# Reversed hot-table order for later lookup groups, and lookups, grams and MLP stages issued two blocks at a time

A Trainium2 kernel in raw Bass, reviewed for correctness before it was run.

## The reference

~~~python
import numpy as np
import jax
import jax.numpy as jnp
def _softmax(x, axis=-1):
    return jax.nn.softmax(x, axis=axis)
def _gelu(x):
    return jax.nn.gelu(x, approximate=True)
def _silu(x):
    return jax.nn.silu(x)
def _sigmoid(x):
    return jax.nn.sigmoid(x)
def _layernorm(x, axis=-1, eps=1e-05):
    m = jnp.mean(x, axis=axis, keepdims=True)
    v = jnp.var(x, axis=axis, keepdims=True)
    return (x - m) / jnp.sqrt(v + eps)
def _scatter_add(tgt, idx, src, axis=0):
    return tgt.at[idx].add(src)
def _segment_sum(src, seg, n):
    return jax.ops.segment_sum(src, seg, n)
kernel_name = 'mk_dlrm_tower_d1_rec_r8_b8615d'
def setup_inputs(seed: int=0):
    np.random.seed(seed)
    _w = jnp.asarray
    def _rec_inputs():
        import jax
        import jax.numpy as jnp
        _tk = jax.random.key(seed)
        ids = jnp.stack([jax.random.randint(jax.random.fold_in(_tk, 200 + f), (2048,), 0, v, jnp.int32) for f, v in enumerate([1250, 12500, 1250, 12500, 125000, 1250, 1000, 1250, 12500, 1250, 12500, 12500, 1250, 12500, 1000, 12500, 12500, 1000, 1250, 1250, 1000, 1000, 1250, 1250, 1250, 1250])], axis=1)
        tbl_0 = 0.05 * jax.random.normal(jax.random.fold_in(_tk, 500 + 0), (1250, 128), jnp.float32)
        tbl_1 = 0.05 * jax.random.normal(jax.random.fold_in(_tk, 500 + 1), (12500, 128), jnp.float32)
        tbl_2 = 0.05 * jax.random.normal(jax.random.fold_in(_tk, 500 + 2), (1250, 128), jnp.float32)
        tbl_3 = 0.05 * jax.random.normal(jax.random.fold_in(_tk, 500 + 3), (12500, 128), jnp.float32)
        tbl_4 = 0.05 * jax.random.normal(jax.random.fold_in(_tk, 500 + 4), (125000, 128), jnp.float32)
        tbl_5 = 0.05 * jax.random.normal(jax.random.fold_in(_tk, 500 + 5), (1250, 128), jnp.float32)
        tbl_6 = 0.05 * jax.random.normal(jax.random.fold_in(_tk, 500 + 6), (1000, 128), jnp.float32)
        tbl_7 = 0.05 * jax.random.normal(jax.random.fold_in(_tk, 500 + 7), (1250, 128), jnp.float32)
        tbl_8 = 0.05 * jax.random.normal(jax.random.fold_in(_tk, 500 + 8), (12500, 128), jnp.float32)
        tbl_9 = 0.05 * jax.random.normal(jax.random.fold_in(_tk, 500 + 9), (1250, 128), jnp.float32)
        tbl_10 = 0.05 * jax.random.normal(jax.random.fold_in(_tk, 500 + 10), (12500, 128), jnp.float32)
        tbl_11 = 0.05 * jax.random.normal(jax.random.fold_in(_tk, 500 + 11), (12500, 128), jnp.float32)
        tbl_12 = 0.05 * jax.random.normal(jax.random.fold_in(_tk, 500 + 12), (1250, 128), jnp.float32)
        tbl_13 = 0.05 * jax.random.normal(jax.random.fold_in(_tk, 500 + 13), (12500, 128), jnp.float32)
        tbl_14 = 0.05 * jax.random.normal(jax.random.fold_in(_tk, 500 + 14), (1000, 128), jnp.float32)
        tbl_15 = 0.05 * jax.random.normal(jax.random.fold_in(_tk, 500 + 15), (12500, 128), jnp.float32)
        tbl_16 = 0.05 * jax.random.normal(jax.random.fold_in(_tk, 500 + 16), (12500, 128), jnp.float32)
        tbl_17 = 0.05 * jax.random.normal(jax.random.fold_in(_tk, 500 + 17), (1000, 128), jnp.float32)
        tbl_18 = 0.05 * jax.random.normal(jax.random.fold_in(_tk, 500 + 18), (1250, 128), jnp.float32)
        tbl_19 = 0.05 * jax.random.normal(jax.random.fold_in(_tk, 500 + 19), (1250, 128), jnp.float32)
        tbl_20 = 0.05 * jax.random.normal(jax.random.fold_in(_tk, 500 + 20), (1000, 128), jnp.float32)
        tbl_21 = 0.05 * jax.random.normal(jax.random.fold_in(_tk, 500 + 21), (1000, 128), jnp.float32)
        tbl_22 = 0.05 * jax.random.normal(jax.random.fold_in(_tk, 500 + 22), (1250, 128), jnp.float32)
        tbl_23 = 0.05 * jax.random.normal(jax.random.fold_in(_tk, 500 + 23), (1250, 128), jnp.float32)
        tbl_24 = 0.05 * jax.random.normal(jax.random.fold_in(_tk, 500 + 24), (1250, 128), jnp.float32)
        tbl_25 = 0.05 * jax.random.normal(jax.random.fold_in(_tk, 500 + 25), (1250, 128), jnp.float32)
        _rk = jax.random.fold_in(_tk, 7)
        r_bottom_output = -0.000520686 + 1.00062 * jax.random.normal(jax.random.fold_in(_rk, 101), (2048, 128), jnp.float32)
        W_top1 = 0.0456912 * jax.random.normal(jax.random.fold_in(_tk, 801), (479, 512), jnp.float32)
        W_top2 = 0.0441942 * jax.random.normal(jax.random.fold_in(_tk, 802), (512, 256), jnp.float32)
        W_top3 = 0.0625 * jax.random.normal(jax.random.fold_in(_tk, 803), (256, 1), jnp.float32)
        b_top1 = jnp.zeros((512,), jnp.float32)
        b_top2 = jnp.zeros((256,), jnp.float32)
        return (r_bottom_output, ids, tbl_0, tbl_1, tbl_2, tbl_3, tbl_4, tbl_5, tbl_6, tbl_7, tbl_8, tbl_9, tbl_10, tbl_11, tbl_12, tbl_13, tbl_14, tbl_15, tbl_16, tbl_17, tbl_18, tbl_19, tbl_20, tbl_21, tbl_22, tbl_23, tbl_24, tbl_25, W_top1, b_top1, W_top2, b_top2, W_top3)
    r_bottom_output, ids, tbl_0, tbl_1, tbl_2, tbl_3, tbl_4, tbl_5, tbl_6, tbl_7, tbl_8, tbl_9, tbl_10, tbl_11, tbl_12, tbl_13, tbl_14, tbl_15, tbl_16, tbl_17, tbl_18, tbl_19, tbl_20, tbl_21, tbl_22, tbl_23, tbl_24, tbl_25, W_top1, b_top1, W_top2, b_top2, W_top3 = _rec_inputs()
    def _L0_rec_setup():
        import jax, jax.numpy as jnp
        import numpy as np
        NUM_FEATURES = 27
        _TRIU_I, _TRIU_J = np.triu_indices(NUM_FEATURES, k=1)
        key = jax.random.key(seed)
        k1, k2 = jax.random.split(key)
        bottom_output = jax.random.normal(k1, (2048, 128), dtype=jnp.float32)
        embeddings = jax.random.normal(k2, (2048, 26, 128), dtype=jnp.float32)
        return {'bottom_output': bottom_output, 'embeddings': embeddings}
    _L0_rec_all = _L0_rec_setup()
    _L0_rec_in = {k: v for k, v in _L0_rec_all.items() if k in ()}
    del _L0_rec_all
    return {'r_bottom_output': r_bottom_output, 'ids': ids, 'tbl_0': tbl_0, 'tbl_1': tbl_1, 'tbl_2': tbl_2, 'tbl_3': tbl_3, 'tbl_4': tbl_4, 'tbl_5': tbl_5, 'tbl_6': tbl_6, 'tbl_7': tbl_7, 'tbl_8': tbl_8, 'tbl_9': tbl_9, 'tbl_10': tbl_10, 'tbl_11': tbl_11, 'tbl_12': tbl_12, 'tbl_13': tbl_13, 'tbl_14': tbl_14, 'tbl_15': tbl_15, 'tbl_16': tbl_16, 'tbl_17': tbl_17, 'tbl_18': tbl_18, 'tbl_19': tbl_19, 'tbl_20': tbl_20, 'tbl_21': tbl_21, 'tbl_22': tbl_22, 'tbl_23': tbl_23, 'tbl_24': tbl_24, 'tbl_25': tbl_25, 'W_top1': W_top1, 'b_top1': b_top1, 'W_top2': W_top2, 'b_top2': b_top2, 'W_top3': W_top3}
def reference(r_bottom_output, ids, tbl_0, tbl_1, tbl_2, tbl_3, tbl_4, tbl_5, tbl_6, tbl_7, tbl_8, tbl_9, tbl_10, tbl_11, tbl_12, tbl_13, tbl_14, tbl_15, tbl_16, tbl_17, tbl_18, tbl_19, tbl_20, tbl_21, tbl_22, tbl_23, tbl_24, tbl_25, W_top1, b_top1, W_top2, b_top2, W_top3):
    import jax
    import jax.numpy as jnp
    def _L0_rec_ref(bottom_output, embeddings):
        import jax, jax.numpy as jnp
        import numpy as np
        NUM_FEATURES = 27
        _TRIU_I, _TRIU_J = np.triu_indices(NUM_FEATURES, k=1)
        all_emb = jnp.concatenate([bottom_output[:, None, :], embeddings], axis=1)
        gram = jnp.einsum('bfd,bgd->bfg', all_emb, all_emb)
        return gram[:, _TRIU_I, _TRIU_J]
    e = jnp.stack([tbl_0[ids[:, 0]], tbl_1[ids[:, 1]], tbl_2[ids[:, 2]], tbl_3[ids[:, 3]], tbl_4[ids[:, 4]], tbl_5[ids[:, 5]], tbl_6[ids[:, 6]], tbl_7[ids[:, 7]], tbl_8[ids[:, 8]], tbl_9[ids[:, 9]], tbl_10[ids[:, 10]], tbl_11[ids[:, 11]], tbl_12[ids[:, 12]], tbl_13[ids[:, 13]], tbl_14[ids[:, 14]], tbl_15[ids[:, 15]], tbl_16[ids[:, 16]], tbl_17[ids[:, 17]], tbl_18[ids[:, 18]], tbl_19[ids[:, 19]], tbl_20[ids[:, 20]], tbl_21[ids[:, 21]], tbl_22[ids[:, 22]], tbl_23[ids[:, 23]], tbl_24[ids[:, 24]], tbl_25[ids[:, 25]]], axis=1)
    z = _L0_rec_ref(r_bottom_output, e)
    z = z.reshape(z.shape[0], -1)
    h = jnp.concatenate([z, r_bottom_output], axis=1)
    h = jnp.maximum(h @ W_top1 + b_top1, 0.0)
    h = jnp.maximum(h @ W_top2 + b_top2, 0.0)
    y = h @ W_top3
    return y
_drawn_inputs = setup_inputs
def setup_inputs(seed=0):
    import zlib
    import numpy as np
    out = dict(_drawn_inputs(seed))
    spreads = {'b_top1': (0.0, 0.1), 'b_top2': (0.0, 0.1)}
    factors = {}
    for name, (base, spread) in spreads.items():
        noise = np.random.default_rng([zlib.crc32(name.encode()), seed]).standard_normal(out[name].shape)
        drawn = base * np.exp(spread * noise) if base else spread * noise
        out[name] = jnp.asarray(drawn.astype(out[name].dtype))
    for name, factor in factors.items():
        out[name] = (out[name] * factor).astype(out[name].dtype)
    return out
~~~

## The kernel before

This version passed the check below.

Parts that the change does not touch are left out, as marked.

~~~python
import concourse.bass as bass
import numpy as np
from concourse import mybir
from contextlib import ExitStack
P = 128
BATCH = 2048
TILES = BATCH // P
D = 128
TABLES = 26
SLOTS = TABLES + 1
PAD = 32
NG = SLOTS - 1
HALF = SLOTS // 2
PAIRS = SLOTS * (SLOTS - 1) // 2
N1, N2 = 512, 256
C1 = N1 // P
PARTS = 2
ALWAYS = 16
SOMETIMES = 4
HOT = TABLES - ALWAYS
HOT_BASE = HOT - SOMETIMES
FOUR = 4
BLOCKS = P // PAD
TILE_COLUMNS = BLOCKS * (1 + ALWAYS // FOUR)
BOTTOM_SLOT = ALWAYS + SOMETIMES
ROWS = 128
RING = 4
TURNED = 2
AHEAD = 2
SHARING = 2
KEPT = 17
STAGES = 5
ONEHOTS = 6
BOTTOMS = 6
PIECE_MAX = 4
BITE = 2
RUNS = 2
SPLIT_STEPS = 6
GROUPS_PER_BANK = 16
CHUNKS = [min(P, PAIRS - P * c) for c in range(-(-PAIRS // P))]
TAKEN = [8, 9, 9, 10, 9, 10, 9]
GROUPS = len(TAKEN)
STARTS = [sum(TAKEN[:n]) for n in range(GROUPS + 1)]
GROUP_OF = [n for n in range(GROUPS) for _ in range(TAKEN[n])]
WIDE = PAD * max(TAKEN)
LAST = BLOCKS * (TILES - 2)
HOTS = [HOT_BASE] + [HOT] * (GROUPS - 1)
THIRD = 3
LATE = HOTS.index(HOT)
FIRST = [sum(HOTS[:n]) for n in range(GROUPS + 1)]
LOOKUPS = [(n, u) for n in range(GROUPS) for u in range(HOTS[n])]
UNITS = []
for _t in range(TILES):
    if HOTS[GROUP_OF[BLOCKS * _t]] == HOT_BASE:
        UNITS.append((_t, None))
    UNITS += [(_t, _j) for _j in range(BLOCKS)]
UNITS_OF = {b: [n for n, (t, j) in enumerate(UNITS) if BLOCKS * t + (j or 0) == b] for b in range(TILES * BLOCKS)}
TURN_FROM, TURN_TO = 16, LAST + 1
BY_DMA = [n for b in range(TURN_FROM, TURN_TO) for n in UNITS_OF[b]]
DIRECT = [n for n in range(len(UNITS)) if n not in BY_DMA]
NTH = {n: k for order in (DIRECT, BY_DMA) for k, n in enumerate(order)}
JOBS = [(2 * m, 2 * m + 1) for m in range(TILES // 2 - 1)] + [(TILES - 2,), (TILES - 1,)]
JOB_OF = {t: (g, tiles.index(t)) for g, tiles in enumerate(JOBS) for t in tiles}
def fold_rows(k):
    ends = [0] + [-(-(HALF + P * (c + 1)) // NG) for c in range(len(CHUNKS) - 1)] + [HALF + 1]
    return ends[k], ends[k + 1]
def hot_slot(u):
    return BOTTOM_SLOT + 1 + u if u < HOT_BASE else ALWAYS + u - HOT_BASE
def pieces(chunks, most):
    return list(range(0, chunks, most)) + [chunks]
def kept(begin, end):
    out = []
# ... lines 73 to 77 left out
def pick(rows):
    order = sorted(range(TABLES), key=lambda f: (rows[f], f))
    return order[:HOT], sorted(order[HOT:])
def features(hot, gathered):
    return [1 + f for f in gathered + hot[HOT_BASE:]] + [0] + [1 + f for f in hot[:HOT_BASE]]
# ... lines 83 to 85 left out
def folded_pairs():
    out = []
    for e in range(HALF, HALF + PAIRS):
        r, c = e // NG, e % NG
        if c >= HALF - r:
            out.append((HALF - r, c + 1))
        else:
            out.append((HALF + r, HALF + 1 + r + c))
    return out
def build(nc, table, rows_in, hot_ids, hot_tables, bottom_t, w1, b1, w2, row_vecs, out):
    fp32, fp32r, i16, i32 = mybir.dt.float32, mybir.dt.float32r, mybir.dt.int16, mybir.dt.int32
    ALU = mybir.AluOpType
    ACT = mybir.ActivationFunctionType
    HC = [t.shape[1] // D for t in hot_tables]
    HC_MAX = max(HC)
    PIECE = [pieces(c, PIECE_MAX) for c in HC]
    BITES = [pieces(c, BITE) for c in HC]
    FIRST_PIECE = [sum(len(p) - 1 for p in PIECE[:u]) for u in range(HOT + 1)]
    PIECE_OF = [(u, h) for u in range(HOT) for h in range(len(PIECE[u]) - 1)]
    ASKED = [(i, u, h) for i, (n, u) in enumerate(LOOKUPS) for h in range(len(BITES[u]) - 1)]
    FIRST_ASKED = [sum(1 for i, u, h in ASKED if LOOKUPS[i][0] < n) for n in range(GROUPS)]
    ASKED_AT = {(i, h): p for p, (i, u, h) in enumerate(ASKED)}
    LATE_PIECES = list(range(FIRST_PIECE[HOT_BASE], FIRST_PIECE[HOT]))
    PER_STEP = -(-len(LATE_PIECES) // SPLIT_STEPS)
    PRODUCTS = [[PARTS * sum(HC[:u]) for u in range(h + 1)] for h in HOTS]
    with ExitStack() as ctx:
        def sb(name, shape, dt=fp32):
            return ctx.enter_context(nc.sbuf_tensor(name, shape, dt))
        def ps(name, shape, dt=fp32):
            return ctx.enter_context(nc.psum_tensor(name, shape, dt))
        def sem(name):
            return ctx.enter_context(nc.semaphore(name))
        ident = sb("ident", [P, P])
        rows_sb = sb("rows_sb", [P, (TILES + 1) * TILE_COLUMNS], i32)
        idx = rows_sb[:, TILE_COLUMNS:(TILES + 1) * TILE_COLUMNS]
        X = sb("X", [P, RING, BLOCKS, D])
        planes = sb("planes", [P, TURNED, BLOCKS, 2, D], i16)
        turned = sb("turned", [P, TURNED, 2 * BLOCKS, P], i16)
        XT = sb("XT", [P, KEPT, PAD, SLOTS])
        ids_wide = sb("ids_wide", [ROWS, HOT, WIDE], i16)
        row_number = sb("row_number", [P, HC_MAX], i16)
        row_value = sb("row_value", [P, HC_MAX])
        minus_number = sb("minus_number", [P, HC_MAX], i16)
        minus_value = sb("minus_value", [P, HC_MAX])
        stage_sb = sb("stage_sb", [ROWS, STAGES * PIECE_MAX * D])
        stage = [stage_sb[:, PIECE_MAX * D * s:PIECE_MAX * D * (s + 1)] for s in range(STAGES)]
        tab = [sb(f"tab{u}", [ROWS, PARTS, HC[u] * D], fp32r) for u in range(HOT)]
        onehot = [sb(f"onehot{s}", [ROWS, BITE, WIDE], fp32r) for s in range(ONEHOTS)]
        bottomT = sb("bottomT", [P, BOTTOMS, P])
        Z = sb("Z", [P, NG, PAD])
# ... lines 136 to 143 left out
        ZT = [stage_sb[:, zt_at[s]:zt_at[s + 1]].rearrange("p (c t s) -> p c t s", t=2, s=P) for s in range(2)]
# ... lines 145 to 210 left out
        def hot_bank(i):
            if i < FIRST[THIRD]:
                return hot_ps[i % 2]
            return (hot_ps[0], hot_ps[1], xt_ps)[(i - FIRST[THIRD]) % 3]
        def width(n):
            return PAD * TAKEN[n]
        def last_bank(c):
            return (zt_ps, gram_ps[:, 0, :], gram_ps[:, 1, :])[c]
        def h1_bank(g, c):
            if g < len(JOBS) - 1:
                return h1_ps[:, 2 * P * (c % 2):2 * P * (c % 2) + P * len(JOBS[g])]
            return (h1_ps, hot_ps[0], hot_ps[1], xt_ps)[c][:, 0:P]
        def slice_of(b, begin=0, end=RUNS):
            n = GROUP_OF[b] + 1
            if n == GROUPS:
                return n, 0, 0
            at = RUNS * (b - STARTS[n - 1])
            slices = RUNS * TAKEN[n - 1]
            return n, PRODUCTS[n][-1] * (at + begin) // slices, PRODUCTS[n][-1] * (at + end) // slices
        def ended(b):
            n, low, high = slice_of(b)
            return [FIRST[n] + u for u in range(HOTS[n % GROUPS]) if low < PRODUCTS[n % GROUPS][u + 1] <= high]
        def placed_in(b):
            early = STARTS[GROUP_OF[b] + 2] - KEPT if GROUP_OF[b] + 2 <= GROUPS else 0
            if b < early:
                return []
            if b == early:
                return [i for k in range(STARTS[GROUP_OF[b]], b + 1) for i in ended(k)]
            return ended(b)
        def pieces_ended(b):
            n, low, high = slice_of(b)
            return [ASKED_AT[FIRST[n] + u, h] for u in range(HOTS[n % GROUPS]) for h in range(len(BITES[u]) - 1)
                    if low < PRODUCTS[n % GROUPS][u] + PARTS * BITES[u][h + 1] <= high]
        def is_shared(p):
            i, u, h = ASKED[p]
            return LOOKUPS[i][0] < SHARING and h == 1 and i > 0
        def shared_until(p):
            return sum(1 for k in range(p) if is_shared(k))
        def is_last(p):
            i, u, h = ASKED[p]
            return h == len(BITES[u]) - 2
        def asked_of(q):
            u, k = PIECE_OF[q]
            return [ASKED_AT[u, h] for h in range(len(BITES[u]) - 1) if PIECE[u][k] <= BITES[u][h] < PIECE[u][k + 1]]
        def wait_bottom(eng, t):
            eng.wait_ge(bottom_in[t // 2 % 3], 16 * (t // BOTTOMS + 1))
        @block.sync
        def _(sp):
            LOW = HOT // 2
# ... lines 260 to 268 left out
            def load_low_ids(n):
                sp.wait_ge(onehot_ready, ASKED_AT[FIRST[n - 1] + LOW, 0])
                if n <= SHARING:
                    sp.wait_ge(onehot_shared, shared_until(ASKED_AT[FIRST[n - 1] + LOW, 0]))
                sp.dma_start(ids_wide[:, 0:LOW, 0:width(n)],
                             hot_ids[n:n + 1, 0:LOW, 0:width(n)].to_broadcast([ROWS, LOW, width(n)])
                             ).then_inc(ids_low_in, 16)
            def load_high_ids(n):
                wait(sp, onehot_ready, ASKED_AT[FIRST[n], 0])
                if 0 < n <= SHARING:
                    sp.wait_ge(onehot_shared, shared_until(ASKED_AT[FIRST[n], 0]))
                sp.dma_start(ids_wide[:, LOW:HOTS[n], 0:width(n)],
                             hot_ids[n:n + 1, LOW:HOTS[n], 0:width(n)].to_broadcast([ROWS, HOTS[n] - LOW, width(n)])
                             ).then_inc(ids_high_in, 16)
            def load_piece(q):
# ... lines 284 to 323 left out
            for b in range(2 * BLOCKS, TILES * BLOCKS):
                n = GROUP_OF[b]
                if b == STARTS[n] and n + 1 < GROUPS:
                    load_low_ids(n + 1)
                turn_units(b)
                if b == STARTS[n] + 2 and n + 1 < GROUPS:
                    load_high_ids(n + 1)
                k = b // (2 * BLOCKS) + 1
                if b % (2 * BLOCKS) == 3 and BOTTOMS // 2 <= k < TILES // 2:
                    load_bottom(k)
            sp.wait_ge(prod_done, TILES)
# ... lines 335 to 337 left out
        def _(pool):
# ... lines 339 to 351 left out
            pool.wait_ge(idx_head_ready, 1)
            for n, (t, j) in enumerate(UNITS):
                if n == UNITS_OF[BLOCKS][0]:
                    pool.wait_ge(idx_ready, 1)
                before = n - RING
                if before >= 0 and before in BY_DMA:
                    pool.wait_ge(planes_ready, NTH[before] + 1)
                elif before >= 0:
                    pool.wait_ge(xt_full, NTH[before] + 1)
                for k in range(FOUR):
                    column = TILE_COLUMNS * t + (k if j is None else BLOCKS + FOUR * j + k)
                    pool.indirect_dma_start(X[:, n % RING, k, :], None, table,
                                            bass.IndirectOffsetOnAxis(idx[:, column:column + 1], 0)
                                            ).then_inc(gathered[n % RING], 16)
        @block.tensor
        def _(pe):
            def transposes(units):
                for n in units:
                    if n in DIRECT:
# ... lines 371 to 375 left out
                        mm.then_inc(xt_full, 1)
            def gram(b, begin=0, end=RUNS):
                t, j = b // BLOCKS, b % BLOCKS
                if begin == 0:
                    pe.wait_ge(xt_moved, UNITS_OF[b][-1] + 1)
                    if b in STARTS:
                        pe.wait_ge(hot_placed, FIRST[GROUP_OF[b] + 1])
                    if j == 0:
                        pe.wait_ge(bottom_placed, t + 1)
                        wait(pe, z_ready, t)
                for pos in range(PAD * j + PAD * begin // RUNS, PAD * j + PAD * end // RUNS):
                    group, q = pos // 4, pos % 4
                    at = NG * (group % GROUPS_PER_BANK)
                    sample = XT[:, b % KEPT, pos % PAD, :]
                    mm = pe.matmul(gram_ps[PAD * q:PAD * q + SLOTS, group // GROUPS_PER_BANK, at:at + NG],
                                   sample, sample[:, 1:SLOTS], start=True, stop=True)
                if end == RUNS:
                    mm.then_inc(gram_full, 1)
            def lookups(n, begin, end):
                for at in range(begin, end):
                    u = sum(1 for p in PRODUCTS[n][1:] if p <= at)
                    i = FIRST[n] + u
                    c, part = (at - PRODUCTS[n][u]) // PARTS, (at - PRODUCTS[n][u]) % PARTS
                    if at == PRODUCTS[n][u]:
                        wait(pe, hot_placed, i - (1 if i < FIRST[3] + 2 else 2))
                    h = sum(1 for begin in BITES[u][1:] if begin <= c)
                    p = ASKED_AT[i, h]
                    if part == 0 and c == BITES[u][h]:
                        if n <= LATE and c in PIECE[u]:
                            pe.wait_ge(part0, FIRST_PIECE[u] + PIECE[u].index(c) + 1)
                            pe.wait_ge(part1, FIRST_PIECE[u] + PIECE[u].index(c) + 1)
                        pe.wait_ge(onehot_ready, p + 1)
                        if is_shared(p):
                            pe.wait_ge(onehot_shared, shared_until(p + 1))
                    mm = pe.matmul(hot_bank(i)[:, 0:width(n)], tab[u][:, part, D * c:D * (c + 1)],
                                   onehot[p % ONEHOTS][:, c - BITES[u][h], 0:width(n)],
                                   start=(c == 0 and part == 0), stop=(c == HC[u] - 1 and part == PARTS - 1))
                    if at + 1 == PRODUCTS[n][u + 1]:
                        mm.then_inc(hot_full, 1)
                    elif part == PARTS - 1 and c + 1 == BITES[u][h + 1]:
                        mm.then_inc(piece_used, 1)
            def z_transposes(t):
                pe.wait_ge(folded_all, t + 1)
                wait(pe, zt_moved, t)
                pairs = folded[:].rearrange("p r c -> p (r c)")[:, HALF:HALF + PAIRS]
                for c, k in enumerate(CHUNKS):
                    mm = pe.transpose(zt_ps[0:k, P * c:P * (c + 1)], pairs[:, P * c:P * c + k], ident[:])
                mm.then_inc(zt_full, 1)
            def layer1(g, c):
                tiles = JOBS[g]
                count = len(tiles)
                if c == 0:
                    if g == 0:
# ... lines 429 to 434 left out
                pe.matmul(h1_bank(g, c), w1_sb[:, len(CHUNKS), P * c:P * (c + 1)],
                          bottomT[:, bottom:bottom + count, :], start=True, stop=False)
                for j, k in enumerate(CHUNKS):
                    mm = pe.matmul(h1_bank(g, c), w1_sb[0:k, j, P * c:P * (c + 1)],
                                   ZT[g % 2][0:k, j, 0:count, :], start=False, stop=(j == len(CHUNKS) - 1))
                mm.then_inc(h1_full, 1)
            def bottoms_last(begin, end):
                g = len(JOBS) - 1
                wait_bottom(pe, TILES - 1)
                pe.wait_ge(h1_moved, C1 * g)
                pe.wait_ge(hot_placed, len(LOOKUPS))
                if end == C1:
                    pe.wait_ge(xt_moved, len(UNITS))
# ... lines 448 to 466 left out
            def layer2(t, begin=0, end=C1):
# ... lines 468 to 476 left out
                if end == C1:
                    mm.then_inc(h2_full, 1)
            def mlp(t, j):
                g = t // 2 - 1
                if j == 1 and t > 0:
                    z_transposes(t - 1)
                if g >= 0:
                    if t % 2 == 0 and j >= 2:
                        layer1(g, j - 2)
                    if t % 2 == 1 and j < 2:
                        layer1(g, j + 2)
                    if t % 2 == 1 and j >= 2:
                        layer2(2 * g + j - 2)
            def step(b):
                t, j = b // BLOCKS, b % BLOCKS
                if t >= 2 and (t % 2 == 1 or j > 0):
                    lookups(*slice_of(b))
                    gram(b, 0, 1)
                    mlp(t, j)
                    gram(b, 1, RUNS)
                    transposes(UNITS_OF[b + 1])
                else:
                    for run in range(RUNS):
                        lookups(*slice_of(b, run, run + 1))
                        gram(b, run, run + 1)
                    transposes(UNITS_OF[b + 1][:-1])
                    mlp(t, j)
                    transposes(UNITS_OF[b + 1][-1:])
            def last_blocks():
                b, t = LAST - 1, TILES - 3
                lookups(*slice_of(b))
                pe.wait_ge(hot_placed, len(LOOKUPS) - 2)
                transposes(UNITS_OF[b + 2])
                gram(b)
                mlp(t, BLOCKS - 1)
                b, t = LAST, TILES - 2
                gram(b)
                z_transposes(t - 1)
                gram(b + 1)
                transposes(UNITS_OF[b + 2])
                layer1(len(JOBS) - 3, 0)
                layer1(len(JOBS) - 3, 1)
                gram(b + 2)
                transposes(UNITS_OF[b + 3])
                layer1(len(JOBS) - 3, 2)
                layer1(len(JOBS) - 3, 3)
                layer2(t - 2)
                gram(b + 3)
                b, t = LAST + BLOCKS, TILES - 1
                transposes(UNITS_OF[b])
                layer2(t - 2)
                z_transposes(t - 1)
                gram(b)
                transposes(UNITS_OF[b + 1])
                layer1(len(JOBS) - 2, 0)
                layer1(len(JOBS) - 2, 1)
                gram(b + 1)
                transposes(UNITS_OF[b + 2])
                layer1(len(JOBS) - 2, 2)
                layer1(len(JOBS) - 2, 3)
                gram(b + 2)
                transposes(UNITS_OF[b + 3])
                bottoms_last(0, C1 - 1)
                gram(b + 3)
                layer2(t - 1, 0, C1 - 1)
                z_transpose_last(0)
# ... lines 543 to 546 left out
                    layer1_last(c, 0)
                z_transpose_last(2)
                for c in range(C1):
                    for j in range(1, len(CHUNKS)):
                        layer1_last(c, j)
                layer2(t)
            pe.wait_ge(ident_ready, 1)
            pe.wait_ge(pads_zero, 1)
            pe.wait_ge(zt_pads_zero, 1)
            for u in range(HOT_BASE):
                lookups(0, PRODUCTS[0][u], PRODUCTS[0][u + 1])
                if u == 2:
                    transposes(UNITS_OF[0][:1])
                if u == 4:
                    transposes(UNITS_OF[0][1:])
            for b in range(LAST - 1):
                step(b)
            last_blocks()
        def move_direct(eng, copy, n):
            t, j = UNITS[n]
            eng.wait_ge(xt_full, NTH[n] + 1)
            if j is None:
                copy(XT[:, BLOCKS * t:BLOCKS * (t + 1), :, ALWAYS:ALWAYS + SOMETIMES],
                     xt_ps[:].rearrange("d (k s f) -> d k s f", s=PAD, f=FOUR)).then_inc(xt_moved, 1)
            else:
                b = BLOCKS * t + j
                wait(eng, gram_full, b - KEPT + 1)
                copy(XT[:, b % KEPT, :, 0:ALWAYS].rearrange("d s (k f) -> d s k f", f=FOUR),
                     xt_ps[:].rearrange("d (k s f) -> d s k f", s=PAD, f=FOUR)).then_inc(xt_moved, 1)
        def move_turned(eng, copy, n):
            t, j = UNITS[n]
            slot = NTH[n] % TURNED
            words = XT[:].bitcast(i16).rearrange("d b s (f h) -> d b s f h", h=2)
            eng.wait_ge(turned_in[slot], 16 * (NTH[n] // TURNED + 1))
            b = BLOCKS * t + j
            wait(eng, gram_full, b - KEPT + 1)
            for h in range(2):
                moved = copy(words[:, b % KEPT, :, 0:ALWAYS, h].rearrange("d s (k f) -> d s k f", f=FOUR),
                             turned[:, slot, h::2, :].rearrange("d k (s f) -> d s k f", f=FOUR))
            moved.then_inc(xt_moved, 1)
        @block.vector
        def _(dve):
            def one_hot(p):
                if p >= len(ASKED):
                    return
                i, u, h = ASKED[p]
                n = LOOKUPS[i][0]
                if p == 0:
                    dve.wait_ge(ids_first_in, 16)
                if h == 0 and u == (1 if n == 0 else 0):
                    dve.wait_ge(ids_low_in, 16 * (n + 1))
                if u == HOT // 2 and h == 0:
                    dve.wait_ge(ids_high_in, 16 * (n + 1))
                before = p - ONEHOTS
                if before >= 0 and is_last(before):
                    dve.wait_ge(hot_full, ASKED[before][0] + 1)
                elif before >= 0:
                    dve.wait_ge(piece_used, sum(1 for k in range(before + 1) if not is_last(k)))
                for c in range(BITES[u][h], BITES[u][h + 1] - (1 if is_shared(p) else 0)):
                    compared = dve.tensor_scalar(onehot[p % ONEHOTS][:, c - BITES[u][h], 0:width(n)],
                                                 ids_wide[:, u, 0:width(n)], row_value[:, c:c + 1], None, ALU.is_equal)
                compared.then_inc(onehot_ready, 1)
            def z_transpose(t):
                dve.wait_ge(gram_full, BLOCKS * (t + 1))
                wait(dve, folded_all, t)
                dve.transpose(Z[:].rearrange("p g (b m) -> p g b m", b=2),
                              gram_ps[:, :, 0:NG * GROUPS_PER_BANK].rearrange("p b (m g) -> p g b m", g=NG)
                              ).then_inc(z_ready, 1)
            def fold(t):
                dve.wait_ge(z_ready, t + 1)
                wait(dve, zt_full, t)
                dve.tensor_copy(folded[:], Z[:, :, HALF::-1].rearrange("p g f -> p f g")).then_inc(folded_high, 1)
                dve.wait_ge(folded_high, t + 1)
                first = PAD * (HALF - 1) + HALF + 1 + PAD + 1
                low = Z[:].rearrange("p g f -> p (g f)")[:, first:first + (PAD + 1) * (HALF - 1)]
                dve.copy_predicated(folded[:, 1:HALF, 0:HALF - 1], fill_mask[:].bitcast(i32),
                                    low.rearrange("p (r c) -> p r c", c=PAD + 1)[:, :, 0:HALF - 1]
                                    ).then_inc(folded_all, 1)
            def fold_last(k):
# ... lines 626 to 631 left out
                dve.wait_ge(last_copied, k + 1)
                first = PAD * (HALF - 1) + HALF + 1 + PAD + 1
                low = Z[:].rearrange("p g f -> p (g f)")[:, first:first + (PAD + 1) * (HALF - 1)]
                low = low.rearrange("p (r c) -> p r c", c=PAD + 1)
                r, e = max(begin, 1), min(end, HALF)
                dve.copy_predicated(folded[:, r:e, 0:HALF - 1], fill_mask[:, r - 1:e - 1, :].bitcast(i32),
                                    low[:, r - 1:e - 1, 0:HALF - 1]).then_inc(last_folded, 1)
            def move_zt(t):
                g, at = JOB_OF[t]
                dve.wait_ge(zt_full, t + 1)
                if t == 0:
                    dve.wait_ge(part1, FIRST_PIECE[HOT])
                wait(dve, h1_full, C1 * (g - 1))
                dve.tensor_copy(ZT[g % 2][:, :, at, :],
                                zt_ps[:, 0:len(CHUNKS) * P].rearrange("p (c s) -> p c s", s=P)).then_inc(zt_moved, 1)
            def layer3(t):
# ... lines 648 to 655 left out
            def split_second(q):
                u, h = PIECE_OF[q]
                at = slice(D * PIECE[u][h], D * PIECE[u][h + 1])
                dve.wait_ge(part0, q + 1)
                dve.tensor_tensor(tab[u][:, 1, at], stage[q % STAGES][:, 0:at.stop - at.start], tab[u][:, 0, at],
                                  ALU.subtract).then_inc(part1, 1)
            def step(b):
                t, j = b // BLOCKS, b % BLOCKS
                if j == 0 and t > 0:
                    z_transpose(t - 1)
                if j == 2 and 0 < t < TILES - 2:
                    move_zt(t - 1)
                freed = pieces_ended(b)
                for p in freed[:1]:
                    one_hot(p + ONEHOTS)
                if 3 <= t < TILES - 2 and t % 2 == 1 and j == 3:
                    layer3(t - 3)
                for p in freed[1:]:
                    one_hot(p + ONEHOTS)
                if j == 0 and t > 0:
                    fold(t - 1)
                for q in LATE_PIECES[PER_STEP * b:PER_STEP * (b + 1)]:
                    split_second(q)
                if t >= 4 and t % 2 == 0 and j == 0:
                    if t == TILES - 2:
                        move_zt(t - 1)
                    layer3(t - 3)
                if t == TILES - 2 and j == 2:
                    layer3(t - 2)
                if t == TILES - 1 and j == 0:
                    move_zt(t - 1)
                    layer3(t - 2)
# ... lines 688 to 695 left out
            dve.wait_ge(rows_counted, 1)
            dve.tensor_copy(row_value[:], row_number[:]).then_inc(row_values, 1)
            dve.wait_ge(minus_counted, 1)
            dve.tensor_copy(minus_value[:], minus_number[:]).then_inc(minus_values, 1)
# ... lines 700 to 707 left out
            for b in range(TILES * BLOCKS):
                step(b)
            z_transpose(TILES - 1)
            for k in range(len(CHUNKS)):
# ... lines 712 to 715 left out
        def _(act):
            def moves(b):
                for n in UNITS_OF.get(b, []):
                    if n in DIRECT:
                        move_direct(act, nc.scalar.copy, n)
                    else:
                        move_turned(act, nc.scalar.copy, n)
            def split_words(units):
# ... lines 724 to 732 left out
            def place_hot(i):
                n, u = LOOKUPS[i]
                act.wait_ge(hot_full, i + 1)
                wait(act, gram_full, STARTS[n + 1] - KEPT)
                for begin, end, at in kept(STARTS[n], STARTS[n + 1]):
                    columns = slice(PAD * (begin - STARTS[n]), PAD * (end - STARTS[n]))
# ... lines 739 to 751 left out
            def relu(g, c):
                tiles = JOBS[g]
                act.wait_ge(h1_full, C1 * g + (c + 1 if g == len(JOBS) - 1 else c - c % 2 + 2))
                if c == 0:
                    wait(act, h2_full, tiles[0] if len(tiles) == 2 else tiles[0] - 1)
                if g == 0 and c == 0:
                    act.wait_ge(part1, FIRST_PIECE[HOT])
                at = P * (tiles[0] % 2)
                act.activation(h1T[:, c, at:at + P * len(tiles)], h1_bank(g, c), ACT.Relu,
                               bias=b1_sb[:, c:c + 1]).then_inc(h1_moved, 1)
            def split_first(q):
                u, h = PIECE_OF[q]
                at = slice(D * PIECE[u][h], D * PIECE[u][h + 1])
                act.wait_ge(stage_in[q % STAGES], 16 * (q // STAGES + 1))
                act.copy(tab[u][:, 0, at], stage[q % STAGES][:, 0:at.stop - at.start]).then_inc(part0, 1)
            def relus(t, j):
                g = t // 2 - 1
                if t < TILES - 2 and g >= 0 and t % 2 == 1 and j % 2 == 0:
                    relu(g, j)
                    relu(g, j + 1)
            def step(b):
                t, j = b // BLOCKS, b % BLOCKS
                relus(t, j)
# ... lines 775 to 787 left out
            def last_blocks():
                b = LAST
                moves(b + 1)
                moves(b + 2)
# ... lines 792 to 796 left out
                place_bottom(TILES - 1)
                b = LAST + BLOCKS
                moves(b)
                moves(b + 1)
# ... lines 801 to 812 left out
            LOW = HOT // 2
            act.dma_start(ids_wide[:, 0:1, 0:width(0)], hot_ids[0:1, 0:1, 0:width(0)].to_broadcast([ROWS, 1, width(0)])
                          ).then_inc(ids_first_in, 16)
            act.dma_start(ids_wide[:, 1:LOW, 0:width(0)],
                          hot_ids[0:1, 1:LOW, 0:width(0)].to_broadcast([ROWS, LOW - 1, width(0)])
                          ).then_inc(ids_low_in, 16)
            act.memzero(zt_ps[:]).then_inc(zt_pads_zero, 1)
            def one_hot_share(p):
                if p >= len(ASKED) or not is_shared(p):
                    return
                i, u, h = ASKED[p]
                n, c = LOOKUPS[i][0], BITES[u][h + 1] - 1
                if n == 0 and u == 1:
                    act.wait_ge(minus_values, 1)
                if u == (1 if n == 0 else 0):
                    act.wait_ge(ids_low_in, 16 * (n + 1))
                if u == HOT // 2:
                    act.wait_ge(ids_high_in, 16 * (n + 1))
                before = p - ONEHOTS
                if before >= 0 and is_last(before):
                    act.wait_ge(hot_full, ASKED[before][0] + 1)
                elif before >= 0:
                    act.wait_ge(piece_used, sum(1 for k in range(before + 1) if not is_last(k)))
                wait(act, onehot_shared, shared_until(p))
                act.activation(distance[:, 0:width(n)], ids_wide[:, u, 0:width(n)], ACT.Abs, bias=minus_value[:, c:c + 1]
                               ).then_inc(distance_ready, 1)
                act.wait_ge(distance_ready, shared_until(p) + 1)
                act.activation(onehot[p % ONEHOTS][:, c - BITES[u][h], 0:width(n)], distance[:, 0:width(n)], ACT.Relu,
                               bias=1.0, scale=-1.0).then_inc(onehot_shared, 1)
            for u in range(HOT_BASE):
# ... lines 843 to 857 left out
            place_bottom(0)
            for b in range(LAST):
                step(b)
            last_blocks()
def kernel(**inputs):
# ... lines 863 to 869 left out
    pos = _np.arange(P)
    lane = PAD * (pos % 4) + pos // 4
    sample = lane[None, :] * TILES + _np.arange(TILES)[:, None]
    listed = rest + hot[HOT_BASE:]
    starts = _np.cumsum([0] + [tables[f].shape[0] for f in listed])[:-1].astype(_np.int32)
    wanted = ids[sample][:, :, listed].reshape(TILES, BLOCKS, PAD, TILE_COLUMNS // BLOCKS, FOUR)
    always = wanted[:, :, :, :-1].transpose(2, 4, 0, 1, 3).reshape(P, TILES, ALWAYS)
    extra = wanted[:, :, :, -1].transpose(2, 3, 0, 1).reshape(P, TILES, BLOCKS)
    columns = _np.concatenate([extra, always], axis=2).reshape(P, TILES * TILE_COLUMNS)
    lists = starts.reshape(TILE_COLUMNS // BLOCKS, FOUR).T
    lists = _np.concatenate([_np.repeat(lists[:, -1:], BLOCKS, axis=1), _np.tile(lists[:, :-1], (1, BLOCKS))], axis=1)
    starts = _np.tile(lists, (PAD, 1))
    hot_ids = _np.zeros((GROUPS, HOT, WIDE), _np.int16)
    blocks = ids[sample][:, :, hot].reshape(TILES * BLOCKS, PAD, HOT)
    for n in range(GROUPS):
        hot_ids[n, :, :PAD * TAKEN[n]] = blocks[STARTS[n]:STARTS[n + 1]].reshape(-1, HOT).T
    feature = features(hot, rest)
    pairs = [pair_row(feature[a], feature[b]) for a, b in folded_pairs()]
    order = pairs + [0] * (P * len(CHUNKS) - PAIRS) + [PAIRS + d for d in range(D)]
    w1 = _np.asarray(inputs["W_top1"])[order].reshape(len(CHUNKS) + 1, P, N1).transpose(1, 0, 2)
    host = {
        "table": _np.concatenate([tables[f] for f in listed], axis=0),
        "rows": _np.concatenate([starts, columns], axis=1),
        "hot_ids": hot_ids,
        "bottom_t": _np.asarray(inputs["r_bottom_output"]).reshape(P, TILES, D).transpose(2, 1, 0),
        "w1": w1,
        "b1": _np.asarray(inputs["b_top1"]).reshape(C1, P).T,
        "w2": _np.asarray(inputs["W_top2"]).reshape(C1, P, N2).transpose(1, 0, 2),
        "vecs": _np.stack([_np.asarray(inputs["b_top2"]), _np.asarray(inputs["W_top3"])[:, 0]])[None],
    }
    for u, f in enumerate(hot):
        padded = _np.pad(tables[f], ((0, -tables[f].shape[0] % ROWS), (0, 0)))
        host[f"hot{u}"] = padded.reshape(-1, ROWS, D).transpose(1, 0, 2).reshape(ROWS, -1)
    nc = _bacc.Bacc("TRN2", target_bir_lowering=False, num_devices=1, dynamic_dma_scratch_size=2048)
    arrays, dram = {}, {}
    for name, a in host.items():
        a = _np.ascontiguousarray(a)
        arrays[f"in_{name}_dram"] = a
        dram[name] = nc.dram_tensor(f"in_{name}_dram", a.shape, _mybir.dt.from_np(a.dtype), kind="ExternalInput").ap()
    out = nc.dram_tensor("out_0_dram", (P, TILES), _mybir.dt.float32, kind="ExternalOutput").ap()
    build(nc, dram["table"], dram["rows"], dram["hot_ids"], [dram[f"hot{u}"] for u in range(HOT)],
          dram["bottom_t"], dram["w1"], dram["b1"], dram["w2"], dram["vecs"], out)
    r = _run(nc, [arrays], core_ids=[0])
    return _np.asarray(r.results[0]["out_0_dram"]).reshape(BATCH, 1)
~~~

## The change

From the third group on, the one-hot lookups visit the hot tables from last to first, so the ten-chunk tables come first. `ORDER` carries this through `LOOKUPS`, `PRODUCTS`, the id rows on the host and the one-hot construction. For the middle blocks the tensor engine works on half tiles: two slices of lookups, then two grams, then two MLP stages. This gives longer runs of similar matmuls, and the reversed order lets the three lookup banks cover the extra run-ahead.

~~~diff
--- before.py
+++ after.py
@@ -47,9 +47,10 @@
 HOTS = [HOT_BASE] + [HOT] * (GROUPS - 1)
 THIRD = 3
 LATE = HOTS.index(HOT)
 FIRST = [sum(HOTS[:n]) for n in range(GROUPS + 1)]
-LOOKUPS = [(n, u) for n in range(GROUPS) for u in range(HOTS[n])]
+ORDER = [list(range(HOTS[n])) if n < 2 else list(range(HOT))[::-1] for n in range(GROUPS)]
+LOOKUPS = [(n, u) for n in range(GROUPS) for u in ORDER[n]]
 UNITS = []
 for _t in range(TILES):
     if HOTS[GROUP_OF[BLOCKS * _t]] == HOT_BASE:
         UNITS.append((_t, None))
@@ -106,9 +107,9 @@
     FIRST_ASKED = [sum(1 for i, u, h in ASKED if LOOKUPS[i][0] < n) for n in range(GROUPS)]
     ASKED_AT = {(i, h): p for p, (i, u, h) in enumerate(ASKED)}
     LATE_PIECES = list(range(FIRST_PIECE[HOT_BASE], FIRST_PIECE[HOT]))
     PER_STEP = -(-len(LATE_PIECES) // SPLIT_STEPS)
-    PRODUCTS = [[PARTS * sum(HC[:u]) for u in range(h + 1)] for h in HOTS]
+    PRODUCTS = [[PARTS * sum(HC[u] for u in order[:k]) for k in range(len(order) + 1)] for order in ORDER]
     with ExitStack() as ctx:
         def sb(name, shape, dt=fp32):
             return ctx.enter_context(nc.sbuf_tensor(name, shape, dt))
         def ps(name, shape, dt=fp32):
@@ -228,9 +229,9 @@
             slices = RUNS * TAKEN[n - 1]
             return n, PRODUCTS[n][-1] * (at + begin) // slices, PRODUCTS[n][-1] * (at + end) // slices
         def ended(b):
             n, low, high = slice_of(b)
-            return [FIRST[n] + u for u in range(HOTS[n % GROUPS]) if low < PRODUCTS[n % GROUPS][u + 1] <= high]
+            return [FIRST[n] + k for k in range(HOTS[n % GROUPS]) if low < PRODUCTS[n % GROUPS][k + 1] <= high]
         def placed_in(b):
             early = STARTS[GROUP_OF[b] + 2] - KEPT if GROUP_OF[b] + 2 <= GROUPS else 0
             if b < early:
                 return []
@@ -238,10 +239,10 @@
                 return [i for k in range(STARTS[GROUP_OF[b]], b + 1) for i in ended(k)]
             return ended(b)
         def pieces_ended(b):
             n, low, high = slice_of(b)
-            return [ASKED_AT[FIRST[n] + u, h] for u in range(HOTS[n % GROUPS]) for h in range(len(BITES[u]) - 1)
-                    if low < PRODUCTS[n % GROUPS][u] + PARTS * BITES[u][h + 1] <= high]
+            return [ASKED_AT[FIRST[n] + k, h] for k, u in enumerate(ORDER[n % GROUPS]) for h in range(len(BITES[u]) - 1)
+                    if low < PRODUCTS[n % GROUPS][k] + PARTS * BITES[u][h + 1] <= high]
         def is_shared(p):
             i, u, h = ASKED[p]
             return LOOKUPS[i][0] < SHARING and h == 1 and i > 0
         def shared_until(p):
@@ -392,12 +393,12 @@
                 if end == RUNS:
                     mm.then_inc(gram_full, 1)
             def lookups(n, begin, end):
                 for at in range(begin, end):
-                    u = sum(1 for p in PRODUCTS[n][1:] if p <= at)
-                    i = FIRST[n] + u
-                    c, part = (at - PRODUCTS[n][u]) // PARTS, (at - PRODUCTS[n][u]) % PARTS
-                    if at == PRODUCTS[n][u]:
+                    k = sum(1 for p in PRODUCTS[n][1:] if p <= at)
+                    i, u = FIRST[n] + k, ORDER[n][k]
+                    c, part = (at - PRODUCTS[n][k]) // PARTS, (at - PRODUCTS[n][k]) % PARTS
+                    if at == PRODUCTS[n][k]:
                         wait(pe, hot_placed, i - (1 if i < FIRST[3] + 2 else 2))
                     h = sum(1 for begin in BITES[u][1:] if begin <= c)
                     p = ASKED_AT[i, h]
                     if part == 0 and c == BITES[u][h]:
@@ -409,9 +410,9 @@
                             pe.wait_ge(onehot_shared, shared_until(p + 1))
                     mm = pe.matmul(hot_bank(i)[:, 0:width(n)], tab[u][:, part, D * c:D * (c + 1)],
                                    onehot[p % ONEHOTS][:, c - BITES[u][h], 0:width(n)],
                                    start=(c == 0 and part == 0), stop=(c == HC[u] - 1 and part == PARTS - 1))
-                    if at + 1 == PRODUCTS[n][u + 1]:
+                    if at + 1 == PRODUCTS[n][k + 1]:
                         mm.then_inc(hot_full, 1)
                     elif part == PARTS - 1 and c + 1 == BITES[u][h + 1]:
                         mm.then_inc(piece_used, 1)
             def z_transposes(t):
@@ -501,8 +502,16 @@
                         gram(b, run, run + 1)
                     transposes(UNITS_OF[b + 1][:-1])
                     mlp(t, j)
                     transposes(UNITS_OF[b + 1][-1:])
+            def half_tile(b):
+                t, j = b // BLOCKS, b % BLOCKS
+                lookups(*slice_of(b))
+                lookups(*slice_of(b + 1))
+                gram(b)
+                gram(b + 1)
+                mlp(t, j)
+                mlp(t, j + 1)
             def last_blocks():
                 b, t = LAST - 1, TILES - 3
                 lookups(*slice_of(b))
                 pe.wait_ge(hot_placed, len(LOOKUPS) - 2)
@@ -558,10 +567,13 @@
                 if u == 2:
                     transposes(UNITS_OF[0][:1])
                 if u == 4:
                     transposes(UNITS_OF[0][1:])
-            for b in range(LAST - 1):
+            for b in range(TURN_FROM):
                 step(b)
+            for b in range(TURN_FROM, LAST - 2, 2):
+                half_tile(b)
+            step(LAST - 2)
             last_blocks()
         def move_direct(eng, copy, n):
             t, j = UNITS[n]
             eng.wait_ge(xt_full, NTH[n] + 1)
@@ -592,20 +604,21 @@
                 i, u, h = ASKED[p]
                 n = LOOKUPS[i][0]
                 if p == 0:
                     dve.wait_ge(ids_first_in, 16)
-                if h == 0 and u == (1 if n == 0 else 0):
+                k = i - FIRST[n]
+                if h == 0 and k == (1 if n == 0 else 0):
                     dve.wait_ge(ids_low_in, 16 * (n + 1))
-                if u == HOT // 2 and h == 0:
+                if k == HOT // 2 and h == 0:
                     dve.wait_ge(ids_high_in, 16 * (n + 1))
                 before = p - ONEHOTS
                 if before >= 0 and is_last(before):
                     dve.wait_ge(hot_full, ASKED[before][0] + 1)
                 elif before >= 0:
                     dve.wait_ge(piece_used, sum(1 for k in range(before + 1) if not is_last(k)))
                 for c in range(BITES[u][h], BITES[u][h + 1] - (1 if is_shared(p) else 0)):
                     compared = dve.tensor_scalar(onehot[p % ONEHOTS][:, c - BITES[u][h], 0:width(n)],
-                                                 ids_wide[:, u, 0:width(n)], row_value[:, c:c + 1], None, ALU.is_equal)
+                                                 ids_wide[:, k, 0:width(n)], row_value[:, c:c + 1], None, ALU.is_equal)
                 compared.then_inc(onehot_ready, 1)
             def z_transpose(t):
                 dve.wait_ge(gram_full, BLOCKS * (t + 1))
                 wait(dve, folded_all, t)
@@ -881,9 +894,9 @@
     starts = _np.tile(lists, (PAD, 1))
     hot_ids = _np.zeros((GROUPS, HOT, WIDE), _np.int16)
     blocks = ids[sample][:, :, hot].reshape(TILES * BLOCKS, PAD, HOT)
     for n in range(GROUPS):
-        hot_ids[n, :, :PAD * TAKEN[n]] = blocks[STARTS[n]:STARTS[n + 1]].reshape(-1, HOT).T
+        hot_ids[n, :HOTS[n], :PAD * TAKEN[n]] = blocks[STARTS[n]:STARTS[n + 1]].reshape(-1, HOT).T[ORDER[n]]
     feature = features(hot, rest)
     pairs = [pair_row(feature[a], feature[b]) for a, b in folded_pairs()]
     order = pairs + [0] * (P * len(CHUNKS) - PAIRS) + [PAIRS + d for d in range(D)]
     w1 = _np.asarray(inputs["W_top1"])[order].reshape(len(CHUNKS) + 1, P, N1).transpose(1, 0, 2)
~~~

## The check

The check is the build for the chip, then a run in the instruction-level simulator with its race detector on. The run must end, and the outputs must be finite and agree with the reference within bounds. The ways it can end:

A. it passes
B. a data race: two accesses to the same memory (SBUF, PSUM or DRAM) that nothing orders, a PSUM bank conflict among them
C. a semaphore race: a wait that different increments can meet, or an increment or clear that is not ordered with a wait and can change what the wait sees
D. deadlock or hang: instructions wait on each other for ever, whether the build finds the cycle, the simulator stops, or the run times out
E. NaN or inf turns up in an output or on the way
F. wrong values: finite, but they differ from the reference by more than the check allows
G. a read of memory that was never written or still holds another tile's data, or an access out of bounds
H. the build refuses the kernel: no space, an operand or instruction that the hardware rules do not allow, or a check of the builder such as low-precision accumulation
I. the chip stops the program with an error

## The review, before the run

**Indexing.** Here HC is 8 for u=0..4 and 10 for u=5..9. `PRODUCTS` for n>=2 becomes 0,20,40,60,80,100,116,132,148,164,180.
- `ended`, `pieces_ended` and `lookups` use position k for counts and `u = ORDER[n][k]` for tables and bites.
- `one_hot` reads `ids_wide[:, k, ...]`, and the host stores `.T[ORDER[n]]`, so the two agree.
- The inner `for k in range(before + 1)` is a generator and does not overwrite k.
- `one_hot_share` still uses u, but only for n<2, where the order is the identity.
- `place_hot` takes the real u from `LOOKUPS`.
- Group 0 fills six id rows and reads six.

**Id reloads.** `load_low_ids` waits for `ASKED_AT[FIRST[n - 1] + LOW, 0]`. That is positional and now covers 25 bites. Safe.

**Tables.** Part waits are skipped for n>=2. PE has already waited for every piece in group 1. Safe.

**One-hot ring.** In blocks 16..53 a slice is 18 or 20 products, about five bites, and six buffers exist. Slice b+1 needs only one-hots issued by DVE `step(b)` or earlier. At t odd, j=3, `layer3` blocks DVE behind `mlp(t,2)`, but slice b+1 already has its one-hots. No cycle.

**Placement against run-ahead.** `place_hot` waits for `gram_full` at `STARTS[n+1] - KEPT`, that is 19, 28, 38 and 47 for n=3..6.
- For 19, `half_tile(18)` issues slices 18 and 19 before gram 18. They reach product 60, so only i=26,27,28 start, and i=28 needs `hot_placed` 26. The old order would have started i=29 at product 48 and hung.
- For 47, slice 47 ends at product 54 and i=59 starts at 60. Safe.
- 28 and 38 are even, so the needed gram belongs to an earlier pair.

**MLP chain.** `z_transposes(t-1)` precedes slice 4t+2, where DVE runs `move_zt`. The relus at j=0 and j=2 wait on layer 1 stages of the previous pair. gram(17) and gram(45) wait for placements that need only slices 16 and 44. Blocks 16..53, then 54, then 55 are each covered once.

**Least trusted: the hand-over of `xt_ps` in `last_blocks`.** With `FIRST[THIRD]` = 26, `(i - 26) % 3 == 2` puts i=64 in `xt_ps`. i=65 goes to `hot_ps[0]`. PE then runs `pe.wait_ge(hot_placed, len(LOOKUPS) - 2)`, which is 64 and proves only that i=0..63 were placed. Next, `transposes(UNITS_OF[b + 2])` writes unit 59 into `xt_ps`.

Before the change, i=64 ended at product 160, inside slice 53 (144..162), so ACT placed it in `step(53)`. PE's `layer2(10)` in `step(54)` must consume relus that open ACT `step(54)`. That ordered the placement although the explicit wait did not.

Now the boundaries are 148, 164 and 180, so `ended(53)` is [63] and `ended(54)` is [64, 65]. ACT reads `xt_ps` for i=64 after those relus. gram(54) waits for `xt_moved` 57, which also lies before it. gram(55), with its wait for 66, comes after the transposes. Nothing shown orders the ACT read of i=64 before the PE write.

The one possible rescue is the omitted body of `transposes`. If it waits for `xt_moved >= n` (59), the move of block 56 follows the placement in ACT order. If it waits only for the previous direct unit (17), the two accesses are unordered. Issuing these transposes ahead of gram(55) with a count below 66 suggests they were meant to run before the last placements finish, which favours the weaker wait. `len(LOOKUPS) - 1` would be the direct count.

Numerics do not change: each lookup still sums its own table in the same chunk order. Shapes and operand rules are as before.

Chances: A 38%, B 47%, C 2%, D 7%, E 1%, F 3%, G 1%, H 1%, I 0%.

Forecast: B

## The result

The version failed with a data race.

~~~text
PsumBankConflict: PSUM bank conflict (core 0): PE WRITE(xt_ps) and the earlier Activation READ(xt_ps) both use PSUM bank 0, partitions 0-31, and nothing orders them: the earlier instruction is Activation instruction #320 and engine PE is only synchronized with Activation instructions through #319. Two engines may not access one 2048-byte PSUM bank within the same 32-partition quadrant at the same time, reads included and whether or not their bytes overlap (here partitions 0-127 on Activation and 0-127 on PE): the bank is one single-ported RAM per partition and the hardware does not arbitrate. On trn2 the NEFF runs to completion and NRT reports TRAINIUM_NC_ERROR_TYPE_PSUM_COLLISION (NRT_EXEC_COMPLETED_WITH_ERR, code 1004), a colliding read can return corrupted data and a colliding Activation or DVE write is mostly dropped; measured for every pairing of a PE write, an Activation read or write and a DVE read or write in one block, clean across quadrants and across banks. Order the two with a semaphore wait, or put them on different banks. (neuron-cc's scheduler fences such pairs, in a pass concourse does not run; Tile serializes the accesses to each PSUM bank.)
Prior Instruction I-7421 : ACT TensorCopy wait:S[gram_full]>=47 out=[dt.float32@XT_set+3478:[[14688, 128], [27, 288]]] in=[dt.float32@xt_ps_set:[[512, 128], [1, 288]]]  update:S[hot_placed]++1
Current Instruction I-5019 :  PE Matmult wait:S[xt_moved]>=18 out=[dt.float32@xt_ps_set:[[512, 128], [1, 128]]] in=[dt.float32@ident_set:[[128, 128], [1, 128]], dt.float32@X_set+1536:[[2048, 128], [1, 128]]] start_tensor_calc=True stop_tensor_calc=True is_transpose=True tile_size=(128, 128) tile_position=(0, 0) 
~~~

## The repair

A later version passed the same check. Against the failing version:

~~~diff
--- before.py
+++ after.py
@@ -508,19 +508,19 @@
                 lookups(*slice_of(b))
                 lookups(*slice_of(b + 1))
                 gram(b)
                 gram(b + 1)
                 mlp(t, j)
                 mlp(t, j + 1)
             def last_blocks():
                 b, t = LAST - 1, TILES - 3
                 lookups(*slice_of(b))
-                pe.wait_ge(hot_placed, len(LOOKUPS) - 2)
+                pe.wait_ge(hot_placed, 1 + max(i for i in range(len(LOOKUPS)) if hot_bank(i) is xt_ps))
                 transposes(UNITS_OF[b + 2])
                 gram(b)
                 mlp(t, BLOCKS - 1)
                 b, t = LAST, TILES - 2
                 gram(b)
                 z_transposes(t - 1)
                 gram(b + 1)
                 transposes(UNITS_OF[b + 2])
                 layer1(len(JOBS) - 3, 0)
~~~

## Why

**The bank.** `xt_ps` serves direct transposes, and from `FIRST[THIRD]` = 26 it is also the third lookup bank. In `hot_bank`, `(i - 26) % 3 == 2` selects it. For i=64 that is 38 % 3 = 2. For i=65 it is 0, which is `hot_ps[0]`. The last lookup held in `xt_ps` is therefore i=64.

**The two instructions.** The prior one is an Activation copy of 288 columns from `xt_ps`, waiting for `gram_full>=47` and incrementing `hot_placed`. Both numbers fit group 6: 32 × 9 = 288 and 64 − 17 = 47. Its output offset is 3478 = 4·32·27 + 22. Ring slot 4 is 55 % 17, the group's first block, and feature slot 22 is `BOTTOM_SLOT + 1 + u` with u=1. In the reversed order u=1 is k=8, so this is `place_hot(64)`.

The current instruction is a PE transpose that reads `X_set+1536`, which is ring slot 3, and waits for `xt_moved>=18`. In `last_blocks`, b=55, and `transposes(UNITS_OF[b + 2])` is unit 59. 59 % 4 = 3, and unit 59 is direct number 18, so the message names this call.

**The missing order.** The line before it, `pe.wait_ge(hot_placed, len(LOOKUPS) - 2)`, waits for 64. That proves i=0..63 placed and leaves out i=64. The wait inside `transposes` covers only early units.

**Why the previous version passed.** The same wait stood there. In the old order i=64 ended at product 160, inside slice 53 (144 to 162), so `ended(53)` put its copy in ACT's `step(53)`. PE's `layer2(10)` in `step(54)` uses `relu(5, 2)` and `relu(5, 3)`, with which ACT opens `step(54)`. Those relus come after the copy in ACT order, so waiting for them ordered the copy as well. (The body of `layer2` and most of ACT's `step` are left out; the wait on the relus, and that `step(b)` makes the copies listed by `placed_in(b)` after its relus, are inferred.)

With `ORDER` reversed the boundaries are 148, 164 and 180. `ended(53)` becomes [63] and `ended(54)` becomes [64, 65], so the copy of i=64 moves behind those relus. PE is "only synchronized with Activation instructions through #319", and the copy is #320. `gram(55)` waits for all 66 placements, but it is issued after the transposes.

**The repair.** One line changes: the count becomes `1 + max(i for i in range(len(LOOKUPS)) if hot_bank(i) is xt_ps)`, which is 65. PE now waits for the increment that `place_hot(64)` itself makes, so the read is finished before the bank is overwritten. This is a cure, not a silenced check, and the count now follows the bank map. i=65 needs no wait here, since it lies in `hot_ps[0]`.

The wait closes no cycle. `place_hot(64)` needs the lookups of slice 54 and the first 47 grams, and PE issued both earlier. The repaired version passed.

**Not part of the fault.** By this arithmetic `half_tile`, the `ids_wide` and `hot_ids` reindexing and the `PRODUCTS` bookkeeping play no part, except that `ORDER` moves the boundaries. No run separates the reordering from `half_tile`, so that split is not run. Nothing shown settles which ACT instruction is #319 or which PE wait covers it.

## On a chip

It could do harm on a chip: the PSUM page of the Trainium skill reports that a TensorE write and a ScalarE read overlapping on one bank and quadrant raise `PSUM_COLLISION` (status 1004) and mostly spoil the read. The printed patterns also share columns (0–127 of the 288 read), so a transpose that lands early would overwrite lookup results for i=64 that have not yet been copied. Whether the two meet in time on silicon is not shown.

## The review in hindsight

The review was right in letter and place. What decided it was tying the hand-over to the last user of the bank: "`(i - 26) % 3 == 2` puts i=64 in `xt_ps`" set against "which is 64 and proves only that i=0..63 were placed". It then asked why the old version passed with the same wait. It found the implicit order through `layer2(10)` and the relus, and showed by 160 against 164 that the copy of i=64 had moved from `ended(53)` to `ended(54)`.

It left one question open because the body of `transposes` is left out: "If it waits for `xt_moved >= n` (59)" the race would be closed. The tool shows `xt_moved>=18`, all units through 17 moved, which is its weaker case. Giving A 38% was a fair reserve on that unseen line.

Its suggested count, `len(LOOKUPS) - 1`, equals the 65 of the repair.

## What to carry to other kernels

When a change reorders work that rotates through shared banks, find the last user of each bank and recompute every hand-over wait, including waits on lines that the change does not touch. A wait that is one too low can pass for as long as some other dependency happens to order the access. A count derived from the bank map, as in the repair, states the requirement that a literal such as `len(LOOKUPS) - 2` leaves to chance.
